# A change to a kernel

A Trainium2 kernel in raw Bass. Each change is traced through the code before it is run; then its result is given, and at the end why.

## The inputs

From the reference program:

~~~python
kernel_name = 'mk_xattn_ffn_d1_seqx_r4_5a819e'
~~~

The reference program's inputs, by name, type and shape:

~~~text
x: float32 [128, 128, 256]
ctx_1024: float32 [128, 128, 256]
L0_xattn_Wq: float32 [256, 256]
L0_xattn_bq: float32 [256]
L0_xattn_Wk: float32 [256, 256]
L0_xattn_bk: float32 [256]
L0_xattn_Wv: float32 [256, 256]
L0_xattn_bv: float32 [256]
L0_xattn_rel_emb: float32 [16, 249]
L0_ffn_gate_w: float32 [16, 256]
L0_ffn_Wg: float32 [16, 512, 256]
L0_ffn_Wu: float32 [16, 512, 256]
L0_ffn_Wd: float32 [16, 256, 512]
L0_ffn_Ws_g: float32 [512, 256]
L0_ffn_Ws_u: float32 [512, 256]
L0_ffn_Ws_d: float32 [256, 512]
~~~

## The kernel

This version passes the check below. Parts that the changes do not touch are left out, as marked.

~~~python
import concourse.bass as bass
from concourse import mybir
from contextlib import ExitStack
B, S, D = 128, 128, 256
H = 16
DK = D // H
E = 16
F = 512
CAP = S * 2 // E
P = 128
DC = D // P
FC = F // P
G = 4
GH = H // G
VW = 32
EARLY = (0, 1)
LW = 32
SCALE = -float(DK) ** -0.5
EPS = 1e-5
LOWEST = -3.0e38
MAXLEN = 125
RELS = 2 * S - 1
# ... lines 23 to 28 stand in the diff
def head_of(group, j):
    return GH * group + j
def wait(eng, sem, n):
    if not (isinstance(n, int) and n <= 0):
        eng.wait_ge(sem, n)
def count(eng, n):
    if not isinstance(n, int):
        eng.compute_val(n)
    return n
def at_least(b, n):
    return not isinstance(b, int) or b >= n
def below(b, n):
    return not isinstance(b, int) or b < n
def live(b):
    return not isinstance(b, int) or 0 <= b < B
# ... lines 44 to 48 left out
def attention_phase(nc, sem, sh, x, ctx_in, wq, wk, wv, bq, bk, bv, rel, gate, x1_d, xn_d, xT_d, lg_d, shared_w):
    with ExitStack() as ctx:
        def sb(name, shape, dt=fp32):
            return ctx.enter_context(nc.sbuf_tensor(name, shape, dt))
        ident, nbias, gate_s = sh.ident, sh.nbias, sh.gate_s
        sc0 = sb("sc0", [P, G, GH, S])
        xt = [sb(f"xt{s}", [P, D]) for s in range(8)]
        pr0 = sb("pr0", [P, G, GH, S])
        sc = [sc0, sb("sc1", [P, G, GH, S])]
        ct = [sb(f"ct{k}", [P, DC, 2, S]) for k in range(2)]
        wq_s = sb("wq_s", [P, DC, D])
        bq_s = sb("bq_s", [P, DC])
        bk_s = sb("bk_s", [P, DC])
        bv_all = sb("bv_all", [P, D])
# ... lines 63 to 68 left out
        xb = [sb(f"xb{s}", [P, D]) for s in range(4)]
        xn = [sb(f"xn{s}", [P, D]) for s in range(2)]
# ... lines 71 to 73 left out
        xT = [sb(f"xT{s}", [P, DC, P]) for s in range(2)]
        qT = [sb(f"qT{k}", [P, 2, DC, P]) for k in range(2)]
        kT = [sb(f"kT{k}", [P, DC, 2, 2, P]) for k in range(2)]
        v1 = [sb(f"v1{s}", [P, H, VW]) for s in range(2)]
        nmax = [sb(f"nmax{s}", [P, G, GH]) for s in range(2)]
        pr = [pr0, sb("pr1", [P, G, GH, S])]
        pT = [sb(f"pT{s}", [P, G, GH, S]) for s in range(2)]
        oT = [sb(f"oT{s}", [P, G, P]) for s in range(2)]
        rinv = [sb(f"rinv{s}", [P, H]) for s in range(2)]
        att = [sb(f"att{s}", [P, D]) for s in range(2)]
        x1 = sh.x1
        st2 = [sb(f"st2{s}", [P, 6]) for s in range(2)]
# ... lines 86 to 91 stand in the diff
        def halves_of(tile):
            return [tile[:, k * 2 * D:(k + 1) * 2 * D].rearrange("p (c n) -> p c n", c=DC) for k in range(2)]
        c_hi = pairs_of(sh.hi[0][0]) + pairs_of(sh.hi[1][0])
        c_lo = pairs_of(sh.lo[0][0]) + pairs_of(sh.lo[1][0])
        wk_in, wv_in = halves_of(sh.raw[2])
        wk_hi, wv_hi = halves_of(sh.hi[2][0])
        wk_lo, wv_lo = halves_of(sh.lo[2][0])
        s_ps = [bank[:, :].rearrange("p (j t) -> p j t", t=S) for bank in sh.banks]
        ring = [sh.high[:, 2 * k:2 * k + 2, :].rearrange("p a (c t) -> p (a c) t", t=P) for k in range(2)]
        front = sh.low[:, 0, :].rearrange("p (a t) -> p a t", t=P)
        k_ps = sh.low[:, 1, 0:2 * S].rearrange("p (j n) -> p j n", j=1)
        o_ps = sh.low[:, 1, :].rearrange("p (g t) -> p g t", t=P)
# ... lines 104 to 139 left out
        exp_done = [sem(f"exp_done{g}") for g in range(G)]
        less_done = [sem(f"less_done{g}") for g in range(G)]
        pt_done = [sem(f"pt_done{g}") for g in range(G)]
        pT_done = [sem(f"pT_done{g}") for g in range(G)]
        av_done = sem("av_done")
        oT_done = sem("oT_done")
        o2_done = sem("o2_done")
        rinv_done = sem("rinv_done")
        att_done = sem("att_done")
        x1_done = sem("x1_done")
        var2 = sem("var2")
        stats2 = sem("stats2")
# ... lines 152 to 157 stand in the diff
        lg_done = sem("lg_done")
        x1_st, x2_st, x2T_st, lg_st = sh.x1_st, sh.x2_st, sh.x2T_st, sh.lg_st
        def rounds(b, s, of):
            return b // of + 1 if isinstance(b, int) else (b - s % of) // of + 1
        def pair(b, s):
            return (b - s % 2) // 2
        def exps_in(g, b):
            return GH * b if g in EARLY else b
        def sync(sp, steps):
            def load_x(b, s):
                wait(sp, xn_done, b - 7)
                wait(sp, xb_done, b - 7)
# ... lines 170 to 174 left out
            def load_bias(g):
                sp.dma_start(nbias[:, g, :, :], bass.AP(rel.tensor, g * GH * RELS, [[1, P], [RELS, GH], [1, S]])
                             ).then_inc(rel_ld[g], 16)
            def load_constants(b):
                if b == -6:
                    load_bias(0)
                    sp.dma_start(bv_all[:, :], bass.AP(bv.tensor, 0, [[0, P], [1, D]])).then_inc(bv_ld, 16)
                elif b == -4:
                    load_bias(1)
                    load_bias(2)
                elif b == -3:
                    load_bias(3)
                    sp.dma_start(gate_s[:, :, 0:E], gate.rearrange("(c p) n -> p c n", p=P)).then_inc(gate_ld, 16)
# ... lines 188 to 195 stand in the diff
            def store_logits(b):
                sp.wait_ge(lg_done, b // 4 + 1 if isinstance(b, int) else (b - 3) // 4 + 1)
                sp.dma_start(lg_d[b // 4 if isinstance(b, int) else (b - 3) // 4], lg[:, :]).then_inc(lg_st, 16)
            def body(b, s):
                if isinstance(b, int) and b == -7:
                    load_x(0, 0)
                    load_ctx(0, 0)
                    load_x(1, 1)
                elif isinstance(b, int) and b == -6:
                    load_ctx(2, 2)
                elif live(b + 7):
                    load_x(b + 7, s + 7)
# ... lines 208 to 211 left out
                if isinstance(b, int) and b == B - 8:
                    for n in range(2):
                        for k in range(4):
                            sp.wait_ge(x2T_st[k], 16 * (n + 1))
                        sp.dma_start(sh.inp[n][:, :, :].rearrange("p b (c t) -> p b c t", c=DC), xT_d[:, 4 * n:4 * n + 4]
# ... lines 217 to 238 left out
        def gpsimd(pool):
            pool.memset(ident[:, :], 0.0).then_inc(sh.ident0, 1)
# ... lines 241 to 245 left out
            pool.affine_select(out=ident[:, :], in_=ident[:, :], compare_op=ALU.not_equal, fill=1.0,
# ... lines 247 to 259 left out
            def keep_residual(b, s):
                if isinstance(b, int) and b == 0:
                    pool.wait_ge(bv_ld, 16)
                pool.wait_ge(x_ld[s % 8], 16 * rounds(b, s, 8))
                wait(pool, x1_done, b - 3)
                pool.tensor_tensor(xb[s % 4][:, :], xt[s % 8][:, :], bv_all[:, :], ALU.add).then_inc(xb_done, 1)
            def less_max(b, s, g):
                pool.wait_ge(max_done[g], GH * (b + 1))
                top = nmax[s % 2][:, g, :].rearrange("p (j o) -> p j o", o=1).to_broadcast([P, GH, S])
                pool.tensor_tensor(sc[s % 2][:, g, :, :], top, sc[s % 2][:, g, :, :],
                                   ALU.subtract).then_inc(less_done[g], 1)
            def ctx_hi(b, s):
                loaded, used = count(pool, 16 * rounds(b, s, 4)), count(pool, b - 6)
                if b == 2:
                    pool.wait_ge(chi_done, 1)
                pool.wait_ge(c_ld[s // 2 % 2], loaded)
                wait(pool, v_done, used)
                pool.tensor_copy(c_hi[s // 2 % 4], ct[s // 2 % 2][:, :, :, :]).then_inc(chi_done, 1)
            def ctx_lo(b, s):
                if b == 2:
                    pool.wait_ge(clo_done, 1)
                pool.wait_ge(chi_done, pair(b, s) + 1)
                pool.tensor_tensor(c_lo[s // 2 % 4], ct[s // 2 % 2][:, :, :, :], c_hi[s // 2 % 4].bitcast(fp32),
                                   ALU.subtract).then_inc(clo_done, 1)
            def residual(b, s):
                pool.wait_ge(att_done, b + 1)
                wait(pool, x2_done, b - 1)
# ... lines 287 to 292 stand in the diff
                if live(b + 1):
                    less_max(b + 1, s + 1, 3)
                if s % 2 == 0:
                    if live(b + 4):
# ... lines 297 to 302 stand in the diff
                        inverse_root(b - 1, s - 1, stats2, mv2, rs2, eps2, rstd2)
                    if live(b + 6) and b > -6:
                        ctx_lo(b + 6, s + 6)
# ... lines 306 to 311 stand in the diff
                        inverse_root(b - 1, s - 1, stats2, mv2, rs2, eps2, rstd2)
                    if live(b + 3):
                        keep_residual(b + 3, s + 3)
            batches(body)
        def tensor(pe, steps):
            pe.wait_ge(sh.ident_made, 1)
            def raise_clock():
                for n in range(10):
                    pe.matmul(s_ps[0][:, n % GH, :], ident[:, :], ident[:, :], start=True, stop=True)
            def transposes(b, s):
                pe.wait_ge(xn_done, b + 1)
                wait(pe, qT_done, b)
                wait(pe, x2T_done, b - 4)
                for c in range(DC):
                    last = pe.transpose(front[:, c, :], xn[s % 2][:, c * P:(c + 1) * P], ident[:, :])
                last.then_inc(t_done, 1)
            def project_q(b, s):
# ... lines 329 to 331 left out
                for m in range(DC):
                    for c in range(DC):
                        last = pe.matmul(front[:, m, :], wq_s[:, c, m * P:(m + 1) * P], xT[s % 2][:, c, :],
                                         start=c == 0, stop=c == DC - 1)
                last.then_inc(q_done, 1)
            def project_k(h, s):
# ... lines 338 to 344 left out
                for n, (w, x, c) in enumerate(parts):
                    last = pe.matmul(k_ps.rearrange("p j (b t) -> p (j b) t", b=2), w[:, c, m * P:(m + 1) * P],
                                     x[s // 2 % 4][:, c, :, :], start=n == 0, stop=n == len(parts) - 1)
                last.then_inc(k_done, 1)
            def rows_T(b, s):
                pe.wait_ge(x2_done, b + 1)
                pe.wait_ge(qT_done, b + 5 if below(b, B - 4) else B)
                if not below(b, B - 4):
                    pe.wait_ge(x2T_done, b)
                for c in range(DC):
                    last = pe.transpose(front[:, DC + c, :], x2[s % 2][:, c * P:(c + 1) * P], ident[:, :])
                last.then_inc(x2t_done, 1)
            def scores(b, s):
                pe.wait_ge(qT_done, b + 1)
                pe.wait_ge(ke_done, b - s % 2 + 2)
                for c in range(DC):
                    for g in range(G):
# ... lines 362 to 364 left out
                        last = pe.matmul(s_ps[g][:, 2 * c:2 * c + 2, :], qT[s // 2 % 2][rows, s % 2, c, :],
                                         kT[s // 2 % 2][rows, c, :, s % 2, :], start=True, stop=True)
                last.then_inc(s_done, 1)
            def probs_T(b, s, g):
# ... lines 369 to 371 left out
                elif g == 2:
                    if below(b, B - 1):
# ... lines 374 to 383 left out
                for j in range(GH):
                    last = pe.transpose(ring[g % 2][:, j, :], pr[s % 2][:, g, j, :], ident[:, :])
                last.then_inc(pt_done[g], 1)
            def project_v(b, s):
# ... lines 388 to 393 left out
                for n, (x, w, c) in enumerate(parts):
                    last = pe.matmul(v_ps, x[s // 2 % 4][:, c, s % 2, :], w[:, c, :],
                                     start=n == 0, stop=n == len(parts) - 1)
                last.then_inc(v_done, 1)
            def weigh_values(b, s):
                pe.wait_ge(v1_done, b + 1)
                wait(pe, oT_done, b)
                pe.wait_ge(ke_done, b + 4 if below(b, B - 3) else B)
                for g in range(G):
                    pe.wait_ge(pT_done[g], b + 1)
                    for j in range(GH):
                        last = pe.matmul(o_ps[32 * j:32 * j + 32, g, :], v1[s % 2][:, head_of(g, j), :],
                                         pT[s % 2][:, g, j, :], start=True, stop=True)
                last.then_inc(av_done, 1)
            def outputs_back(b, s):
                pe.wait_ge(oT_done, b + 1)
                if below(b, B - 1):
# ... lines 411 to 413 left out
                for g in range(G):
                    last = pe.transpose(ring[1][:, g, :], oT[s % 2][:, g, :], ident[:, :])
                last.then_inc(o2_done, 1)
            def logits(b):
                pe.wait_ge(x2T_done, b + 1)
                pe.wait_ge(pT_done[0], b + 4 if below(b, B - 3) else B)
                if not below(b, B - 3):
# ... lines 421 to 423 left out
                for c in range(DC):
                    for j in range(4):
                        last = pe.matmul(lg_ps[LW * j:LW * j + LW, :], gate_s[:, c, :], x2T[j][:, c, :],
                                         start=c == 0, stop=c == DC - 1)
                last.then_inc(lgp_done, 1)
            def body(b, s):
# ... lines 430 to 446 left out
                if s % 4 == 2 and live(b - 3) and below(b, B):
# ... lines 448 to 452 left out
                if live(b - 2) and below(b, B + 1):
# ... lines 454 to 489 left out
        def scalar(act, steps):
# ... lines 491 to 497 left out
            def front_T(b, s):
                act.wait_ge(t_done, b + 1)
                wait(act, q_done, b - 1)
                act.activation(xT[s % 2][:, :, :], front[:, 0:DC, :], ACT.Copy).then_inc(xT_done, 1)
            def values(b, s):
                act.wait_ge(v_done, b + 1)
                wait(act, av_done, b - 1)
                act.activation(v1[s % 2][:, :, 0:DK], v_ps.rearrange("p (h d) -> p h d", d=DK),
                               ACT.Copy).then_inc(v1_done, 1)
            def logits_out(b):
                act.wait_ge(lgp_done, b // 4 + 1 if isinstance(b, int) else (b - 3) // 4 + 1)
                act.wait_ge(v_done, b + 5 if below(b, B - 4) else B)
                if at_least(b, 4):
                    act.wait_ge(lg_st, 16 * (b // 4 if isinstance(b, int) else (b - 3) // 4))
                act.activation(lg[:, :], lg_ps, ACT.Copy).then_inc(lg_done, 1)
            def rows(b, s):
# ... lines 514 to 516 left out
                if at_least(b, 4):
                    act.wait_ge(x2T_st[s % 4], 16 * (rounds(b, s, 4) - 1))
                act.activation(x2T[s % 4][:, :, :], front[:, DC:2 * DC, :], ACT.Copy).then_inc(x2T_done, 1)
# ... lines 520 to 529 left out
            def probs_out(b, s, g):
                act.wait_ge(pt_done[g], b + 1)
                wait(act, av_done, b - 1)
                act.activation(pT[s % 2][:, g, :, :], ring[g % 2][:, :, :], ACT.Copy).then_inc(pT_done[g], 1)
            def outputs(b, s):
                act.wait_ge(av_done, b + 1)
                wait(act, o2_done, b - 1)
                act.activation(oT[s % 2][:, :, :], o_ps[:, :, :], ACT.Copy).then_inc(oT_done, 1)
            def first_ctx_hi():
                act.wait_ge(c_ld[0], 16)
                act.activation(c_hi[0], ct[0][:, :, :, :], ACT.Copy).then_inc(chi_done, 1)
            def weights_hi(hi, src, ld):
                act.wait_ge(ld, 16)
                act.activation(hi, src, ACT.Copy).then_inc(whi_done, 1)
            def negate_bias(g):
                act.wait_ge(rel_ld[g], 16)
                act.activation(nbias[:, g, :, :], nbias[:, g, :, :], ACT.Copy, scale=-1.0).then_inc(nbias_done, 1)
# ... lines 547 to 616 left out
        def vector(dve, steps):
            def stats(src, b, s, st, mv, var, done):
                dve.bn_stats(st[s % 2][:, :], src[:, :]).then_inc(var, 1)
                ready = count(dve, b + 1)
                dve.wait_ge(v1_made, 5)
                dve.wait_ge(var, ready)
                dve.bn_aggr(mv[s % 2][:, :], st[s % 2][:, :]).then_inc(done, 1)
            def stats_in(b, s):
                dve.wait_ge(x_ld[s % 8], 16 * rounds(b, s, 8))
                dve.bn_stats(st1[s % 2][:, :], xt[s % 8][:, :]).then_inc(var1, 1)
                ready = count(dve, b + 1)
                dve.wait_ge(v1_made, 5)
                dve.wait_ge(var1, ready)
                dve.bn_aggr(mv1[s // 2 % 2][:, s % 2, :], st1[s % 2][:, :]).then_inc(stats1, 1)
            def norm_in(b, s):
                k = s // 2 % 2
                dve.wait_ge(rstd1, pair(b, s) + 1)
                wait(dve, t_done, b - 1)
                dve.tensor_scalar(xn[s % 2][:, :], xt[s % 8][:, :], mv1[k][:, s % 2, 0:1], rs1[k][:, s % 2, 0:1],
                                  ALU.subtract, ALU.mult).then_inc(xn_done, 1)
# ... lines 637 to 643 stand in the diff
                dve.wait_ge(q_done, b + 1)
                wait(dve, s_done, b - 3)
                dve.scalar_tensor_tensor(qT[s // 2 % 2][:, s % 2, :, :], front[:, 0:DC, :], scale[:, 0:1],
                                         bq_neg[:, :].rearrange("p (c o) -> p c o", o=1).to_broadcast([P, DC, P]),
                                         ALU.mult, ALU.add).then_inc(qT_done, 1)
            def keys(h, s):
                m = s % 2
                dve.wait_ge(k_done, h + 1)
                wait(dve, s_done, h - m - 2)
                if isinstance(h, int) and h == 0:
                    dve.wait_ge(const_dve, 3)
                dve.scalar_tensor_tensor(kT[s // 2 % 2][:, m, :, :, :].rearrange("p j b t -> p j (b t)"),
                                         k_ps.to_broadcast([P, 2, 2 * S]), bk_s[:, m:m + 1],
                                         parity[:, :].rearrange("p (j o) -> p j o", o=1).to_broadcast([P, 2, 2 * S]),
# ... lines 658 to 664 left out
            def add_bias_and_max(b, s, g):
                ready, used = count(dve, b + 1), count(dve, exps_in(g, b - 1))
                dve.wait_ge(nbias_done, g + 1)
                dve.wait_ge(s_done, ready)
                wait(dve, exp_done[g], used)
# ... lines 670 to 688 left out
            def parities():
                dve.wait_ge(sh.ident_made, 1)
                dve.wait_ge(par0, 4)
                blocks = ident[:, :].rearrange("p (a j d) -> p j a d", j=2, d=DK)
# ... lines 693 to 704 left out
            dve.memset(gate_s[:, :, E:LW], 0.0).then_inc(v1_made, 1)
# ... lines 706 to 779 left out
def ffn_phase(nc, ctx, sem, sh, xT_d, x1_d, xn_rows, lg_d, w_src, out):
    Q = 4
    R = CAP // Q
    N = R * P
    SH = B // Q
    HEAD = 14
    LAST = SH + E * Q - 1
    out_rows = out.rearrange("b t d -> (b t) d")
    def sb(name, shape, dt=fp32):
        return ctx.enter_context(nc.sbuf_tensor(name, shape, dt))
    ident = sh.ident
# ... lines 791 to 793 left out
    for s in range(2):
        hhi.append(sb(f"hhi{s}", [P, FC, N], f32r))
        hlo.append(sb(f"hlo{s}", [P, FC, N], f32r))
    res = [sb(f"res{s}", [P, Q, D]) for s in range(2)]
    logit = sb("r_logit", [P, E, S])
    ex = sb("r_exp", [P, E, S])
    score = sb("r_score", [P, E, S])
    rest = sb("r_rest", [P, E, S])
    top = sb("r_max", [P, S])
    tot = sb("r_sum", [P, S])
    inv = sb("r_inv", [P, S])
    place = sb("r_place", [P, E, CAP], u32)
    place_f = sb("r_place_f", [P, E * CAP])
    first_row = sb("r_first_row", [P, 1], u32)
# ... lines 808 to 813 stand in the diff
    yo = [sb(f"yo{s}", [P, Q, D]) for s in range(2)]
    x_ps, y_ps = sh.low, sh.high
    g_ps, u_ps = sh.banks[0:2], sh.banks[2:4]
    ident_made = sh.ident_made
    rows_made = sem("r_rows_made")
    lg_ld = sem("r_lg_ld")
    step = sem("r_step")
    soft = sem("r_soft")
    gidx_done = sem("r_gidx_done")
    x_ld = sh.x_ld
    r_ld = [sem(f"f_r_ld{s}") for s in range(2)]
# ... lines 825 to 831 stand in the diff
    gu_done = sem("f_gu_done")
    gelu_done = sem("f_gelu_done")
    hid_done = sem("f_hid_done")
    hhi_done = sem("f_hhi_done")
    hlo_done = sem("f_hlo_done")
    y_done = sem("f_y_done")
    o_done = sem("f_o_done")
    ya_done = sem("f_ya_done")
    yb_done = sem("f_yb_done")
    o_st = [sem(f"f_o_st{s}") for s in range(2)]
    y_st = [sem(f"f_y_st{s}") for s in range(2)]
    def shared_steps(eng, body):
        for n in range(HEAD):
            body(n, n % 2)
        with eng.Fori(HEAD // 2, SH // 2 - 1) as i:
            for s in range(2):
                body(2 * i + s, s)
        for n in range(SH - 2, SH):
            body(n, n % 2)
    def expert_steps(eng, body):
        for e in range(2):
            for q in range(Q):
                body(SH + Q * e + q, e, e % 2, q)
        with eng.Fori(1, E // 2 - 1) as i:
            for es in range(2):
                for q in range(Q):
                    body(SH + Q * (2 * i + es) + q, 2 * i + es, es, q)
        for e in range(E - 2, E):
            for q in range(Q):
                body(SH + Q * e + q, e, e % 2, q)
    def rounds(n, s):
        return n // 2 + 1 if isinstance(n, int) else (n - s) // 2 + 1
    def sync(sp):
        def load_tokens(n, s):
            wait(sp, xlo_done, n - 1)
            sp.dma_start(inp[s][:, :, :].rearrange("p b (c t) -> p b c t", c=DC), xT_d[:, bass.ds(n * Q, Q)]
                         ).then_inc(x_ld[s], 16)
        def load_residual(n, s):
            wait(sp, o_done, n - 1)
            sp.dma_start(res[s][:, :, :], x1_d[bass.ds(n * Q, Q)].rearrange("b t d -> t b d")
                         ).then_inc(r_ld[s], 16)
        def store(n, s):
            sp.wait_ge(o_done, n + 1)
            sp.dma_start(out[bass.ds(n * Q, Q)].rearrange("b t d -> t b d"), yo[s][:, :, :]).then_inc(o_st[s], 16)
        def load_weight(e, k):
# ... lines 877 to 882 stand in the diff
                sp.wait_ge(sh.x2_st[s], 16 * B // 2)
            for s in range(4):
                sp.wait_ge(sh.x2T_st[s], 16 * B // 4)
            sp.wait_ge(sh.lg_st, 16 * B // 4)
            sp.dma_start(logit[:, :, :], lg_d.rearrange("i (j e) t -> (i j) e t", e=LW)[:, 0:E, :]).then_inc(lg_ld, 16)
# ... lines 888 to 893 stand in the diff
                load_residual(n + 1, 1 - s)
        def remaining():
            load_routing()
# ... lines 897 to 906 stand in the diff
    def gpsimd(pool):
        pool.wait_ge(step, 1)
        pool.iota(first_row[:, :], pattern=[[0, 1]], base=0, channel_multiplier=S).then_inc(rows_made, 1)
        def indices(e, es):
            if at_least(e, 2):
                for s in range(2):
                    pool.wait_ge(xg_ld[s], 16 * R * (Q // 2) * (e - 1))
# ... lines 914 to 924 stand in the diff
                    in_offset=bass.IndirectOffsetOnAxis(ap=idx_e[es][:, q * R + r:q * R + r + 1], axis=0),
                ).then_inc(xg_ld[q % 2], 16)
        def scatter(n, e, es, q):
            ready = count(pool, n - SH + 1)
            before = count(pool, 16 * R * (Q // 2) * e)
            late = isinstance(n, int) and n >= LAST - 1
            pool.wait_ge(o_st[0], 16 * SH // 2)
            if not late:
                pool.wait_ge(ya_done, ready)
                pool.wait_ge(yb_done, ready)
            if q == 0:
                for s in range(2):
                    wait(pool, y_st[s], before)
            for r in range(R):
                if late:
                    pool.wait_ge(row_out[r % 2], 2 * (n - LAST + 1) + r // 2 + 1)
                pool.indirect_dma_start(
                    out=out_rows, in_=yo[q % 2][:, r, :], in_offset=None,
                    out_offset=bass.IndirectOffsetOnAxis(ap=idx_e[es][:, q * R + r:q * R + r + 1], axis=0),
# ... lines 944 to 947 left out
        pool.wait_ge(xlo_done, SH - 1)
        gather(SH, 0, 0, 0)
        pool.wait_ge(xlo_done, SH)
        gather(SH + 1, 0, 0, 1)
        for s in range(2):
            pool.wait_ge(o_st[s], 16 * SH // 2)
        def body(n, e, es, q):
            if q == 1 and below(e, E - 1):
                indices(e + 1, 1 - es)
            if q < Q - 2:
                gather(n + 2, e, es, q + 2)
            elif below(e, E - 1):
                gather(n + 2, e + 1, 1 - es, q + 2 - Q)
            if q > 0:
                scatter(n - 1, e, es, q - 1)
            elif at_least(e, 1):
                scatter(n - 1, e - 1, 1 - es, Q - 1)
        expert_steps(pool, body)
        scatter(SH + E * Q - 1, E - 1, 1, Q - 1)
        for s in range(2):
# ... lines 968 to 982 stand in the diff
                pe.wait_ge(xhi_done, n + 1)
            wait(pe, hid_done, FC * n + f - 1)
            for k, bank in ((0, g_ps[f % 2]), (1, u_ps[f % 2])):
                if f == 0 and weights_in is not None:
                    pe.wait_ge(sh.lo_done, weights_in + k + 1)
                parts = [(w, x, c) for c in range(DC)
                         for w, x in ((sh.hi, xhi), (sh.hi, xlo), (sh.lo, xhi))]
                for m, (w, x, c) in enumerate(parts):
                    last = pe.matmul(bank[:, :], w[k][ws][:, c * F + f * P:c * F + (f + 1) * P],
                                     x[s][:, c, :], start=m == 0, stop=m == len(parts) - 1)
            last.then_inc(gu_done, 1)
        def down(n, s, ws, weights_in, shared):
# ... lines 995 to 997 left out
            if shared or isinstance(n, int) and n == SH:
                wait(pe, o_done, n)
            else:
                pe.wait_ge(ya_done, n - SH)
                pe.wait_ge(yb_done, n - SH)
            for r in range(Q):
                last = rows(y_ps[:, r, :], s, ws, r)
            last.then_inc(y_done, 1)
        def rows(acc, s, ws, r):
            parts = [(h, w, f) for f in range(FC)
                     for h, w in ((hhi, sh.hi), (hhi, sh.lo), (hlo, sh.hi))]
            for m, (h, w, f) in enumerate(parts):
                last = pe.matmul(acc, h[s][:, f, r * P:(r + 1) * P], w[2][ws][:, f * D:(f + 1) * D],
                                 start=m == 0, stop=m == len(parts) - 1)
            return last
        def late_down(n, r):
            if r == 0:
                pe.wait_ge(hlo_done, FC * (n + 1))
            if n == LAST - 1:
                pe.wait_ge(ya_done, n - SH)
                pe.wait_ge(yb_done, n - SH)
                pe.wait_ge(xlo_done, LAST + 1)
            else:
                pe.wait_ge(row_out[r % 2], r // 2 + 1)
            rows(late_rows[r], n % 2, 1, r).then_inc(row_done, 1)
        def shared_body(n, s):
            if isinstance(n, int) and n == 0:
                return
            if isinstance(n, int) and n == 1:
                return down(0, 0, 1, 0, True)
# ... lines 1028 to 1035 stand in the diff
            if isinstance(n, int) and n == LAST:
                return last_step()
            up(n, q % 2, es, 0, 3 * (e + 1) if q == 0 else None)
            up(n, q % 2, es, 1, None)
            if q > 0:
# ... lines 1041 to 1048 stand in the diff
            up(LAST, 1, 1, 0, None)
            up(LAST, 1, 1, 1, None)
            late_down(LAST - 1, 0)
            late_down(LAST - 1, 1)
            up(LAST, 1, 1, 2, None)
            up(LAST, 1, 1, 3, None)
            late_down(LAST - 1, 2)
            late_down(LAST - 1, 3)
            for r in range(R):
                late_down(LAST, r)
        def remaining():
            shared_steps(pe, shared_body)
            expert_steps(pe, expert_body)
        steps = Steps()
        steps.up, steps.remaining = up, remaining
        return steps
    def scalar(act):
        def tokens_hi(n, s):
            act.wait_ge(x_ld[s], 16 * rounds(n, s))
            wait(act, gu_done, FC * (n - 1))
# ... lines 1069 to 1077 stand in the diff
                act.wait_ge(y_st[q % 2], 16 * R * (rounds(n - SH, q % 2) - 1))
            else:
                act.wait_ge(o_st[q % 2], 16 * SH // 2)
            act.wait_ge(we_done, e + 1)
            for r in range(R // 2):
                last = act.activation(yo[q % 2][:, r, :], y_ps[:, r, :], ACT.Copy,
                                      scale=w_e[es][:, q * R + r:q * R + r + 1])
            last.then_inc(ya_done, 1)
        def hidden(n, f):
            act.wait_ge(gu_done, FC * n + f + 1)
            wait(act, hid_done, FC * n + f - 1)
            act.activation(act_g[f % 2], g_ps[f % 2][:, :], ACT.Gelu).then_inc(gelu_done, 1)
        def hidden_hi(n, s, f):
# ... lines 1091 to 1093 left out
            act.activation(hhi[s][:, f, :], hid[f % 2], ACT.Copy).then_inc(hhi_done, 1)
        def late_row(n, r):
            q = n % 2
            act.wait_ge(row_done, R * (n - LAST + 1) + r + 1)
            act.wait_ge(we_done, E)
            act.wait_ge(y_st[q], 16 * R * (rounds(n - SH, q) - 1))
            k = (n - SH) % Q * R + r
            act.activation(yo[q][:, r, :], late_rows[r], ACT.Copy, scale=w_e[1][:, k:k + 1]).then_inc(row_out[0], 1)
# ... lines 1102 to 1104 left out
        def shared_body(n, s):
# ... lines 1106 to 1113 left out
            if below(n, SH - 1):
# ... lines 1115 to 1121 left out
        def expert_body(n, e, es, q):
# ... lines 1123 to 1132 left out
            elif at_least(e, 1):
                out_half(n - 1, e - 1, 1 - es, Q - 1)
            if below(e, E - 1) or q < Q - 1:
                slots_hi(n + 1, (q + 1) % Q)
# ... lines 1137 to 1150 left out
    def vector(dve):
        def per_token(t):
            return t[:, :].rearrange("p (o t) -> p o t", o=1).to_broadcast([P, E, S])
# ... lines 1154 to 1184 left out
        def row_numbers():
            dve.wait_ge(rows_made, 1)
            dve.wait_ge(step, 5 * E)
            dve.tensor_copy(place_f[:, :], place[:, :, :].rearrange("p e r -> p (e r)")).then_inc(step, 1)
            dve.tensor_copy(first_row_f[:, :], first_row[:, :]).then_inc(step, 1)
            dve.wait_ge(step, 5 * E + 2)
# ... lines 1191 to 1204 left out
        def weight_parts(e, es, k):
            dve.wait_ge(sh.loaded[k], 16 * (e + 2))
            if at_least(e, 1):
                dve.wait_ge(y_done, SH + Q * (e - 1))
            dve.tensor_copy(sh.hi[k][es][:, :], sh.raw[k][:, :]).then_inc(sh.hi_done, 1)
            dve.wait_ge(sh.hi_done, 3 * (e + 1) + k + 1)
            dve.tensor_tensor(sh.lo[k][es][:, :], sh.raw[k][:, :], sh.hi[k][es][:, :].bitcast(fp32),
                              ALU.subtract).then_inc(sh.lo_done, 1)
        def shares(e, es):
            wait(dve, ya_done, Q * (e - 1))
            wait(dve, yb_done, Q * (e - 1))
            dve.tensor_copy(w_e[es][:, :], wts[:, bass.ds(e, 1), :]).then_inc(we_done, 1)
        def tokens_lo(n, s):
            dve.wait_ge(xhi_done, n + 1)
            wait(dve, gu_done, FC * (n - 1))
            dve.tensor_tensor(xlo[s][:, :, :].rearrange("p c (b t) -> p c b t", t=S),
# ... lines 1221 to 1230 stand in the diff
            wait(dve, hlo_done, FC * n + f - 1)
            dve.tensor_tensor(hid[f % 2], u_ps[f % 2][:, :], act_g[f % 2],
                              ALU.mult).then_inc(hid_done, 1)
        def hidden_lo(n, s, f):
            dve.wait_ge(hhi_done, FC * n + f + 1)
            if f == 0:
                wait(dve, y_done, n - 1)
            dve.tensor_tensor(hlo[s][:, f, :], hid[f % 2], hhi[s][:, f, :].bitcast(fp32),
                              ALU.subtract).then_inc(hlo_done, 1)
        def finish(n, s):
            dve.wait_ge(y_done, n + 1)
            dve.wait_ge(r_ld[s], 16 * rounds(n, s))
            if at_least(n, 2):
                dve.wait_ge(o_st[s], 16 * (rounds(n, s) - 1))
            dve.tensor_tensor(yo[s][:, :, :], y_ps[:, :, :], res[s][:, :, :], ALU.add).then_inc(o_done, 1)
        def out_half(n, e, es, q):
            dve.wait_ge(y_done, n + 1)
            if at_least(n, SH + 2):
                dve.wait_ge(y_st[q % 2], 16 * R * (rounds(n - SH, q % 2) - 1))
            else:
                dve.wait_ge(o_st[q % 2], 16 * SH // 2)
            dve.wait_ge(we_done, e + 1)
            for r in range(R // 2, R):
                last = dve.tensor_scalar(yo[q % 2][:, r, :], y_ps[:, r, :], w_e[es][:, q * R + r:q * R + r + 1],
                                         None, ALU.mult)
            last.then_inc(yb_done, 1)
        def late_row(n, r):
            q = n % 2
            dve.wait_ge(row_done, R * (n - LAST + 1) + r + 1)
            dve.wait_ge(we_done, E)
            dve.wait_ge(y_st[q], 16 * R * (rounds(n - SH, q) - 1))
            k = (n - SH) % Q * R + r
            dve.tensor_scalar(yo[q][:, r, :], late_rows[r], w_e[1][:, k:k + 1], None, ALU.mult).then_inc(row_out[1], 1)
        def shared_body(n, s):
            if isinstance(n, int) and n == 0:
                return
            if isinstance(n, int) and n == 1:
                return finish(0, 0)
            product(n, 0)
            hidden_lo(n, s, 0)
            product(n, 1)
# ... lines 1272 to 1277 stand in the diff
            else:
                slots_lo(n + 1, 0)
            product(n, 2)
            hidden_lo(n, s, 2)
            product(n, 3)
            hidden_lo(n, s, 3)
            if isinstance(n, int):
                if 2 <= n < 5:
                    weight_parts(0, 0, n - 2)
                elif 7 <= n < 11:
                    choose(4 * (n - 7) + 2)
                elif n == 12:
                    shares(0, 0)
        def expert_body(n, e, es, q):
            s = q % 2
            final = isinstance(n, int) and n == LAST
            product(n, 0)
# ... lines 1295 to 1300 stand in the diff
                out_half(n - 1, e, es, q - 1)
            elif at_least(e, 1):
                out_half(n - 1, e - 1, 1 - es, Q - 1)
            else:
                finish(n - 1, 1)
            if below(e, E - 1) or q < Q - 1:
                slots_lo(n + 1, (q + 1) % Q)
            product(n, 2)
            hidden_lo(n, s, 2)
            product(n, 3)
            hidden_lo(n, s, 3)
            if q == 0 and below(e, E - 1):
                shares(e + 1, 1 - es)
            elif q > 0 and below(e, E - 1):
# ... lines 1315 to 1329 left out
class Shared:
    def __init__(self, nc, ctx, sem):
        def sb(name, shape, dt=fp32):
            return ctx.enter_context(nc.sbuf_tensor(name, shape, dt))
        self.ident = sb("ident", [P, P])
        self.nbias = sb("nbias", [P, G, GH, S])
# ... lines 1336 to 1344 left out
        self.x1 = [sb(f"x1{s}", [P, D]) for s in range(2)]
        self.x2 = [sb(f"x2{s}", [P, D]) for s in range(2)]
        self.x2T = [sb(f"x2T{s}", [P, DC, P]) for s in range(4)]
        self.lg = sb("lg", [P, S])
        self.x1_st = [sem(f"x1_st{s}") for s in range(2)]
        self.x2_st = [sem(f"x2_st{s}") for s in range(2)]
        self.x2T_st = [sem(f"x2T_st{s}") for s in range(4)]
        self.lg_st = sem("lg_st")
        self.inp = [sb(f"inp{s}", [P, 4, D]) for s in range(2)]
        self.xhi = [sb(f"xhi{s}", [P, DC, 4 * P], f32r) for s in range(2)]
        self.xlo = [sb(f"xlo{s}", [P, DC, 4 * P], f32r) for s in range(2)]
        self.x_ld = [sem(f"f_x_ld{s}") for s in range(2)]
        self.xhi_done = sem("f_xhi_done")
        self.xlo_done = sem("f_xlo_done")
        self.banks = [ctx.enter_context(nc.psum_tensor(f"bank{k}", [P, 4 * P], fp32)) for k in range(4)]
        self.low = ctx.enter_context(nc.psum_tensor("low", [P, DC, 4 * P], fp32))
        self.high = ctx.enter_context(nc.psum_tensor("high", [P, 4, D], fp32))
def program(nc, x, ctx_in, wq, bq, wk, bk, wv, bv, rel, gate, wg, wu, wd, sg, su, sd, out):
    x1_d = nc.dram_tensor("x1_rows", [B, S, D], fp32).ap()
    xn_d = nc.dram_tensor("normed_rows", [B, S, D], fp32).ap()
    xT_d = nc.dram_tensor("normed_rows_transposed", [P, B, DC, S], fp32).ap()
    lg_d = nc.dram_tensor("router_logits", [B // 4, 4 * LW, S], fp32).ap()
    with ExitStack() as ctx:
        def sem(name):
            return ctx.enter_context(nc.semaphore(name))
        sh = Shared(nc, ctx, sem)
        att = attention_phase(nc, sem, sh, x, ctx_in, wq, wk, wv, bq, bk, bv, rel, gate, x1_d, xn_d, xT_d, lg_d,
                              (sg, su, sd))
        ffn = ffn_phase(nc, ctx, sem, sh, xT_d, x1_d, xn_d.rearrange("b t d -> (b t) d"), lg_d, (wg, wu, wd), out)
        block = ctx.enter_context(nc.Block())
        @block.sync
        def _(sp):
            steps = ffn.sync(sp)
            att.sync(sp, steps)
            steps.remaining()
# ... lines 1380 to 1401 left out
def kernel(**inputs):
# ... lines 1403 to 1410 left out
    at = [j + n_rel if j < 0 else min(j, n_rel - 1) for j in range(MAXLEN - S, MAXLEN - S + RELS)]
    for n in ("L0_xattn_Wq", "L0_xattn_Wk"):
        laid[n] = np.ascontiguousarray(laid[n].reshape(D, G, DC, 2 * DK).transpose(0, 2, 1, 3).reshape(D, D))
# ... lines 1414 to 1416 left out
    laid[_INS[1]] = np.ascontiguousarray(laid[_INS[1]][:, :, ::-1].reshape(B // 2, 2, DC, P, S).transpose(0, 3, 2, 1, 4))
    nc = bacc.Bacc("TRN2", target_bir_lowering=False, num_devices=1)
    args = [nc.dram_tensor(f"in_{n}", laid[n].shape, mybir.dt.from_np(laid[n].dtype), kind="ExternalInput").ap()
            for n in _INS]
    out = nc.dram_tensor("out_0", (B, S, D), fp32, kind="ExternalOutput").ap()
# ... lines 1422 to 1424 left out
~~~

## The check

Each version is built for the chip and then run in the instruction-level simulator with its race detector on. The run must end, and the outputs must be finite and agree with the reference within bounds. A version can fail by a data race, a semaphore race, a deadlock, NaN or inf, wrong values, a read of memory that it has not written, or a refusal by the build. The simulator fills memory that was never written with NaN and refuses most reads of bytes that still belong to an earlier tile.

## Change 1, to the kernel above

~~~diff
--- before.py
+++ after.py
@@ -23,6 +23,7 @@
 fp32 = mybir.dt.float32
 f32r = mybir.dt.float32r
 u32 = mybir.dt.uint32
+u16 = mybir.dt.uint16
 ALU = mybir.AluOpType
 ACT = mybir.ActivationFunctionType
 AX = mybir.AxisListType
@@ -86,6 +87,7 @@
         mv2 = [sb(f"mv2{s}", [P, 2]) for s in range(2)]
         rs2 = [sb(f"rs2{s}", [P, 2]) for s in range(2)]
         x2 = sh.x2
+        x2w = [sb(f"x2w{s}", [P, D]) for s in range(2)]
         x2T, lg = sh.x2T, sh.lg
         def pairs_of(tile):
             return [tile[:, k * 2 * D:(k + 1) * 2 * D].rearrange("p (c b t) -> p c b t", c=DC, b=2) for k in range(2)]
@@ -152,6 +154,7 @@
         eps2 = sem("eps2")
         rstd2 = sem("rstd2")
         x2_done = sem("x2_done")
+        x2w_done = sem("x2w_done")
         x2t_done = sem("x2t_done")
         x2T_done = sem("x2T_done")
         lgp_done = sem("lgp_done")
@@ -188,8 +191,8 @@
             def store_rows(b, s):
                 sp.wait_ge(x1_done, b + 1)
                 sp.dma_start(x1_d[b], x1[s % 2][:, :]).then_inc(x1_st[s % 2], 16)
-                sp.wait_ge(x2_done, b + 1)
-                sp.dma_start(xn_d[b], x2[s % 2][:, :]).then_inc(x2_st[s % 2], 16)
+                sp.wait_ge(x2w_done, b + 1)
+                sp.dma_start(xn_d[b], x2w[s % 2][:, :]).then_inc(x2_st[s % 2], 16)
             def store_rows_T(b, s):
                 sp.wait_ge(x2T_done, b + 1)
                 sp.dma_start(xT_d[:, b], x2T[s % 4][:, :, :]).then_inc(x2T_st[s % 4], 16)
@@ -287,6 +290,12 @@
                 if at_least(b, 2):
                     pool.wait_ge(x1_st[s % 2], 16 * (rounds(b, s, 2) - 1))
                 pool.tensor_tensor(x1[s % 2][:, :], att[s % 2][:, :], xb[s % 4][:, :], ALU.add).then_inc(x1_done, 1)
+            def split_words(b, s):
+                pool.wait_ge(x2_done, b + 1)
+                wait(pool, x2_st[s % 2], 16 * (rounds(b, s, 2) - 1))
+                pool.tensor_copy(x2w[s % 2][:, :].bitcast(u16).rearrange("p (h d) -> p h d", h=2),
+                                 x2[s % 2][:, :].bitcast(u16).rearrange("p (d h) -> p h d", h=2)
+                                 ).then_inc(x2w_done, 1)
             def body(b, s):
                 if live(b):
                     less_max(b, s, 2)
@@ -297,6 +306,8 @@
                         first_roots(b + 4, s + 4)
                     if live(b - 1):
                         residual(b - 1, s - 1)
+                    if live(b - 2):
+                        split_words(b - 2, s - 2)
                     if live(b + 6) and b > -6:
                         ctx_hi(b + 6, s + 6)
                     if live(b - 1):
@@ -306,6 +317,8 @@
                 else:
                     if live(b - 1):
                         residual(b - 1, s - 1)
+                    if live(b - 2):
+                        split_words(b - 2, s - 2)
                     if live(b + 2):
                         keep_residual(b + 2, s + 2)
                     if live(b - 1):
@@ -637,7 +650,7 @@
             def second_norm(b, s):
                 dve.wait_ge(rstd2, b + 1)
                 wait(dve, x2t_done, b - 1)
-                wait(dve, x2_st[s % 2], 16 * (rounds(b, s, 2) - 1))
+                wait(dve, x2w_done, b - 1)
                 dve.tensor_scalar(x2[s % 2][:, :], x1[s % 2][:, :], mv2[s % 2][:, 0:1], rs2[s % 2][:, 0:1],
                                   ALU.subtract, ALU.mult).then_inc(x2_done, 1)
             def queries(b, s):
@@ -808,6 +821,8 @@
     first_row_f = sb("r_first_row_f", [P, 1])
     gidx = sb("gidx", [P, E * CAP], u32)
     wts = sb("wts", [P, E, CAP])
+    words = sb("words", [P, Q * 2 * DC, P], u16)
+    slots = sb("slots", [P, DC, N])
     idx_e = [sb(f"idx{s}", [P, CAP], u32) for s in range(2)]
     w_e = [sb(f"share{s}", [P, CAP]) for s in range(2)]
     inp, xhi, xlo = sh.inp, sh.xhi, sh.xlo
@@ -825,7 +840,8 @@
     xg_ld = [sem(f"f_xg_ld{s}") for s in range(2)]
     idx_done = sem("f_idx_done")
     we_done = sem("f_we_done")
-    xt_done = sem("f_xt_done")
+    turned = sem("f_turned")
+    joined = sem("f_joined")
     xhi_done, xlo_done = sh.xhi_done, sh.xlo_done
     row_done = sem("f_row_done")
     row_out = [sem(f"f_row_out{k}") for k in range(2)]
@@ -877,6 +893,12 @@
             sp.wait_ge(sh.lo_done, 3 * e + k + 1)
             sp.dma_start(sh.raw[k][:, :].rearrange("p (c n) -> p c n", c=DC if k < 2 else FC),
                          w_src[k][e].rearrange("(c p) n -> p c n", p=P)).then_inc(sh.loaded[k], 16)
+        def turn_words(n, q):
+            m = n - SH
+            sp.wait_ge(xg_ld[q % 2], 16 * R * rounds(m, q % 2))
+            wait(sp, joined, m)
+            sp.dma_start_transpose(words[:, :, :], inp[q % 2][:, :, :].rearrange("p r d -> p (r d)").bitcast(u16)
+                                   ).then_inc(turned, 16)
         def load_routing():
             for s in range(2):
                 sp.wait_ge(sh.x1_st[s], 16 * B // 2)
@@ -888,6 +910,8 @@
         def shared_body(n, s):
             if not isinstance(n, int) or 0 < n < SH - 2:
                 load_tokens(n + 2, s)
+            if isinstance(n, int) and n == SH - 1:
+                turn_words(SH, 0)
             if at_least(n, 1):
                 store(n - 1, 1 - s)
             if below(n, SH - 1):
@@ -897,10 +921,16 @@
             for k in range(3):
                 load_weight(0, k)
             shared_steps(sp, shared_body)
-            store(SH - 1, 1)
-            for e in range(1, E):
-                for k in range(3):
-                    load_weight(e, k)
+            for m in range(E * Q):
+                e, q = m // Q, m % Q
+                if m < E * Q - 1:
+                    turn_words(SH + m + 1, (q + 1) % Q)
+                if m == 0:
+                    store(SH - 1, 1)
+                    for k in range(3):
+                        load_weight(1, k)
+                if q > 0 and e < E - 2:
+                    load_weight(e + 2, q - 1)
         steps = Steps()
         steps.load_tokens, steps.load_residual, steps.remaining = load_tokens, load_residual, remaining
         return steps
@@ -914,11 +944,11 @@
                     pool.wait_ge(y_st[s], 16 * R * (Q // 2) * (e - 1))
             pool.tensor_copy(idx_e[es][:, :], gidx[:, bass.ds(e * CAP, CAP)]).then_inc(idx_done, 1)
         def gather(n, e, es, q):
-            ready, used = count(pool, e + 1), count(pool, n - SH - 1)
+            ready, used = count(pool, e + 1), count(pool, 16 * (n - SH - 1))
             pool.wait_ge(gidx_done, 1)
             if q == 0:
                 pool.wait_ge(idx_done, ready)
-            wait(pool, xt_done, used)
+            wait(pool, turned, used)
             for r in range(R):
                 pool.indirect_dma_start(
                     out=inp[q % 2][:, r, :], out_offset=None, in_=xn_rows,
@@ -968,15 +998,6 @@
             pool.wait_ge(y_st[s], 16 * R * E * Q // 2)
     late_rows = [y_ps[:, 0, :], y_ps[:, 2, :], x_ps[:, 0, 0:D], x_ps[:, 1, 0:D]]
     def tensor(pe):
-        def slots_T(n, q):
-            m = n - SH
-            pe.wait_ge(xg_ld[q % 2], 16 * R * rounds(m, q % 2))
-            wait(pe, xlo_done, n)
-            for r in range(R):
-                for c in range(DC):
-                    last = pe.transpose(x_ps[:, c, r * P:(r + 1) * P], inp[q % 2][:, r, c * P:(c + 1) * P],
-                                        ident[:, :])
-            last.then_inc(xt_done, 1)
         def up(n, s, ws, f, weights_in):
             if f == 0:
                 pe.wait_ge(xlo_done, n + 1)
@@ -1028,8 +1049,6 @@
             up(n, s, 1, 0, None)
             up(n, s, 1, 1, None)
             down(n - 1, 1 - s, 1, None, True)
-            if not below(n, SH - 1):
-                slots_T(n + 1, 0)
             up(n, s, 1, 2, None)
             up(n, s, 1, 3, None)
         def expert_body(n, e, es, q):
@@ -1041,8 +1060,6 @@
                 down(n - 1, (q - 1) % 2, es, 3 * (e + 1) if q == 1 else None, False)
             else:
                 down(n - 1, 1, 1 - es, None, isinstance(e, int) and e == 0)
-            if below(e, E - 1) or q < Q - 1:
-                slots_T(n + 1, (q + 1) % Q)
             up(n, q % 2, es, 2, None)
             up(n, q % 2, es, 3, None)
         def last_step():
@@ -1069,9 +1086,9 @@
             act.activation(xhi[s][:, :, :].rearrange("p c (b t) -> p c b t", t=S),
                            inp[s][:, :, :].rearrange("p b (c t) -> p c b t", c=DC), ACT.Copy).then_inc(xhi_done, 1)
         def slots_hi(n, q):
-            act.wait_ge(xt_done, n - SH + 1)
+            act.wait_ge(joined, n - SH + 1)
             wait(act, gu_done, FC * (n - 1))
-            act.activation(xhi[q % 2][:, :, :], x_ps[:, :, :], ACT.Copy).then_inc(xhi_done, 1)
+            act.activation(xhi[q % 2][:, :, :], slots[:, :, :], ACT.Copy).then_inc(xhi_done, 1)
         def out_half(n, e, es, q):
             act.wait_ge(y_done, n + 1)
             if at_least(n, SH + 2):
@@ -1221,10 +1238,19 @@
                               inp[s][:, :, :].rearrange("p b (c t) -> p c b t", c=DC),
                               xhi[s][:, :, :].bitcast(fp32).rearrange("p c (b t) -> p c b t", t=S),
                               ALU.subtract).then_inc(xlo_done, 1)
+        def join_words(n):
+            dve.wait_ge(turned, 16 * (n - SH + 1))
+            dve.wait_ge(xhi_done, n)
+            halves = words[:, :, :].rearrange("p (r h c) b -> p h c r b", h=2, c=DC)
+            for h in range(2):
+                last = dve.tensor_copy(
+                    slots[:, :, :].bitcast(u16).rearrange("p c (r b h) -> p h c r b", r=R, h=2)[:, h, :, :, :],
+                    halves[:, h, :, :, :])
+            last.then_inc(joined, 1)
         def slots_lo(n, q):
             dve.wait_ge(xhi_done, n + 1)
             wait(dve, gu_done, FC * (n - 1))
-            dve.tensor_tensor(xlo[q % 2][:, :, :], x_ps[:, :, :], xhi[q % 2][:, :, :].bitcast(fp32),
+            dve.tensor_tensor(xlo[q % 2][:, :, :], slots[:, :, :], xhi[q % 2][:, :, :].bitcast(fp32),
                               ALU.subtract).then_inc(xlo_done, 1)
         def product(n, f):
             dve.wait_ge(gelu_done, FC * n + f + 1)
@@ -1272,6 +1298,8 @@
             hidden_lo(n, s, 1)
             if isinstance(n, int):
                 routing(n)
+            if not below(n, SH - 1):
+                join_words(n + 1)
             finish(n - 1, 1 - s)
             if below(n, SH - 1):
                 tokens_lo(n + 1, 1 - s)
@@ -1295,6 +1323,8 @@
             hidden_lo(n, s, 0)
             product(n, 1)
             hidden_lo(n, s, 1)
+            if below(e, E - 1) or q < Q - 1:
+                join_words(n + 1)
             if final:
                 late_row(n - 1, 1)
             elif q > 0:
~~~

### Trace

**Step 1. The hunks in order.**
- `u16` is defined.
- `x2w`, two tiles of [P, 256] fp32, is allocated in the attention stack. `x2w_done` is new.
- `store_rows` waits on `x2w_done` and stores `x2w` to `xn_d`.
- `split_words` is added on Pool, called for b-2 after `residual(b-1)`.
- `second_norm` swaps its `x2_st` wait for `x2w_done >= b-1`.
- `words` (u16, 4096 B), `slots` (fp32, 4096 B), `turned` and `joined` are new. `xt_done` goes.
- SP gets `turn_words` (a DMA transpose) and interleaves it with weight loads.
- `gather` waits on `turned`.
- PE loses `slots_T`. `slots_hi` and `slots_lo` read `slots`, and DVE gets `join_words`.

**Step 2. Layout.** `split_words` writes u16 column h*256+d of a row from source column 2d+h. After a gather, `inp` viewed as 2048 u16 has column r*512+h*256+c*128+p. The transpose splits this into 16 blocks of 128, so block k = 4r+2h+c, partition p, column b. `"p (r h c) b -> p h c r b"` matches that with h=2, c=2, r=4. The destination index in `slots` is c*1024+r*256+2b+h, the half h of fp32 (c, r*128+b). The removed PE code put `inp[:, r, c*P+p]` at `x_ps[p, c, r*P+b]`, the same place. Halves keep their order. A u16 value stays below 2^24, so Pool and DVE copies are exact. Both DVE copies in `join_words` have a partition dimension and three free dimensions, of equal shape (2, 4, 128).

**Step 3. Does anything else read `xn_d`?** The printed readers are the gathers only. The shared expert loads `xT_d`, fed from `x2T`, which ACT copies from PE's transposes of unchanged `x2`.

**Step 4. `x2`/`x2w` hazards.** For b=0 and 1, `16*(rounds-1)` is 0 and skipped. For b=2 split waits for `x2_st[0] >= 16`, the store of batch 0. Norm b overwrites `x2[b%2]`, last read by split(b-2), whose count is b-1: exactly the new wait. PE's read is covered by `x2t_done`. The store waits for b+1. For b=127, split waits for 16*63, the store of 125.

**Step 5. Can Pool lock up there?** Body b runs residual(b-1), then split(b-2), which needs norm(b-2). That needs the inverse root of b-2, issued in Pool body b-1. Norm(b) needs split(b-2) and also inverse root b, issued in body b+1, later than the split. The x1 store of b-3 that residual(b-1) wants can follow the x2w store of b-4, whose split ran in body b-2. No cycle appears. The last split needs body B+1. The `batches` bounds are left out; PE's guard `below(b, B + 1)` at least indicates bodies past B. DVE's exact placement of `second_norm` is also left out.

**Step 6. `x2w` is not in `Shared`, so can FFN tiles overwrite it while its store flies?** Attention sizes printed sum to 95584 B before `x2w`, plus small hidden tiles. FFN: hhi/hlo 32768, res 8192, four routing tiles 32768, top/tot/inv 1536, place and place_f 2048, first rows 8, gidx and wts 2048, words and slots 8192, idx and w_e 256. So `yo` spans about 87816 to 96008, and `yo[1]` may touch `x2w[0]`. Its first writer is `finish(1, 1)`, which waits for `r_ld[1] >= 16`. In the printed structure `load_residual(1, 1)` is issued by SP in `shared_body(0)`, after `load_routing` waited for `x2_st` at 16*64 on both. The store is therefore finished first. `yo[0]` now lies over pT/oT; `finish(0)` waits for `y_done >= 1`, which PE signals after its attention reads. The same chain through `x1_st` covers `att`, which Pool read.

**Step 7. Space.** Printed and inferable shared tiles come to roughly 103680 B. With 97632 B of attention this is about 201 KB decimal, against about 208 KiB. The hidden part of `Shared` is not exact, but the margin exceeds 10 KB.

**Step 8. Operand rules of the transpose.** It is issued from SP, which the Trainium skill's DMA page requires (HWDGE only). Destination is SBUF, elements are 2 bytes, partitions 128. The page names bf16 and fp16; u16 has the same width. The page also asks for 32-byte alignment: `words` follows two 4-byte tiles, so this depends on allocator padding, which is not shown. It is a residual risk. Only SP transposes, so the silent corruption of two transposing streams does not arise.

**Step 9. Transpose hazards.** Turn m waits for `xg_ld[m%2] >= 64*rounds(m)`: 64 for m=0 and 1, 128 for m=2, 2048 for m=63. It waits for `joined >= m`, so `words` is free. Since join m-1 itself waited for `turned >= 16*m`, two turns never share the semaphore in flight. Gather m waits for `turned >= 16*(m-1)`, the turn of m-2, last reader of that `inp`. Gathers 0 and 1 keep their `xlo_done` waits of 31 and 32.

**Step 10. `slots` hazards.** Join(n) waits for `xhi_done >= n`, so ACT finished slots_hi(n-1). DVE's slots_lo(n-1) was consumed by PE's up(n-1), whose gelu products DVE has since waited for. The read after write on DVE passes through `joined`, ACT's `xhi_done` n+1, and `slots_lo`'s wait. The first of two copies has no increment but precedes the last on strict-FIFO DVE.

**Step 11. Does SP's new order deadlock?** In `shared_body(31)`, turn 0 needs gather 0, which needs tokens already split in body 29. Store 30 follows. The residual loads and stores that finish(30) wants are earlier. At m=0, turn 1 needs join 0 (DVE body 31) and gather 1. Then store(31) needs `o_done >= 32`, from expert body 32, whose join(33) needs turn 1, already issued. Loads of expert 1 need `lo_done` 4 to 6, long met. At m=1, turn 2 needs gather 2, after Pool's `o_st` wait, met by store(31). Then load_weight(2,0) waits for `lo_done >= 7`, the split of expert 1 at body q=1, which needs load(1,0). Turn 3 comes after and is wanted only in the next DVE body. At e=13, q=3 load (15,2) is the last; every expert from 2 to 15 is covered. Turn 63 is issued at m=62 and nothing at 63, matching `join_words` being skipped at LAST.

**Step 12. ACT against join.** Join comes after hidden_lo(n,1), so ACT must run hidden_hi(n,1) before slots_hi. The ACT lines above slots_hi are left out; their shape mirrors DVE's.

**Step 13. Removed PE waits.** `up` still waits for `xlo_done`. Apart from one another, which `row_out` orders, the late rows in `x_ps` now meet only old attention reads, long ordered by later waits.

**Step 14. Weighing.** No fault was followed to a failure. The riskiest new access is `yo[1]` possibly over the non-shared `x2w`, closed by `load_routing`'s `x2_st` wait ahead of `load_residual(1, 1)`. Remaining doubts are transpose alignment and the left-out placement lines. The forecast is a pass.

Verdict before the run: it passes the check (chance of passing: 81 in 100).

### Result

The version produced NaN or inf.

~~~text
NonfiniteError: x2w0 has 57 nan elements, 0.1739501953125%
~~~

## Trying a fix

The message counts NaN in `x2w0`, declared fp32: 57 of 128*256 = 32768 elements is 0.1739501953125%. `split_words` puts the 256 low halves of a row in front, so two unrelated low halves fill each of its first 128 fp32 words. Their top half is mantissa bits; about 1 in 256 has an all-ones exponent field, or about 64 of 16384 words. Their bits are intact, but change 1 stores `x2w` as fp32. Packed words must carry an integer type throughout, by declaration or by a view at each access that reads them: the same slip lies in `xn_d`, and `inp`, which the gathers fill, has to match its type in the gather. `slots` is also half-written between the two join copies. Declaring these four u32, with fp32 views wherever real numbers pass, covers a check by tensor or by access type; a cast at the store alone would leave the gather.

~~~diff
--- before.py
+++ after.py
@@ -88,5 +88,5 @@
         rs2 = [sb(f"rs2{s}", [P, 2]) for s in range(2)]
         x2 = sh.x2
-        x2w = [sb(f"x2w{s}", [P, D]) for s in range(2)]
+        x2w = [sb(f"x2w{s}", [P, D], u32) for s in range(2)]
         x2T, lg = sh.x2T, sh.lg
         def pairs_of(tile):
@@ -217,5 +217,5 @@
                         for k in range(4):
                             sp.wait_ge(x2T_st[k], 16 * (n + 1))
-                        sp.dma_start(sh.inp[n][:, :, :].rearrange("p b (c t) -> p b c t", c=DC), xT_d[:, 4 * n:4 * n + 4]
+                        sp.dma_start(sh.inp[n][:, :, :].bitcast(fp32).rearrange("p b (c t) -> p b c t", c=DC), xT_d[:, 4 * n:4 * n + 4]
                                      ).then_inc(sh.x_ld[n], 16)
                 if isinstance(b, int) and b == 0:
@@ -823,5 +823,5 @@
     wts = sb("wts", [P, E, CAP])
     words = sb("words", [P, Q * 2 * DC, P], u16)
-    slots = sb("slots", [P, DC, N])
+    slots = sb("slots", [P, DC, N], u32)
     idx_e = [sb(f"idx{s}", [P, CAP], u32) for s in range(2)]
     w_e = [sb(f"share{s}", [P, CAP]) for s in range(2)]
@@ -881,5 +881,5 @@
         def load_tokens(n, s):
             wait(sp, xlo_done, n - 1)
-            sp.dma_start(inp[s][:, :, :].rearrange("p b (c t) -> p b c t", c=DC), xT_d[:, bass.ds(n * Q, Q)]
+            sp.dma_start(inp[s][:, :, :].bitcast(fp32).rearrange("p b (c t) -> p b c t", c=DC), xT_d[:, bass.ds(n * Q, Q)]
                          ).then_inc(x_ld[s], 16)
         def load_residual(n, s):
@@ -1085,9 +1085,9 @@
             wait(act, gu_done, FC * (n - 1))
             act.activation(xhi[s][:, :, :].rearrange("p c (b t) -> p c b t", t=S),
-                           inp[s][:, :, :].rearrange("p b (c t) -> p c b t", c=DC), ACT.Copy).then_inc(xhi_done, 1)
+                           inp[s][:, :, :].bitcast(fp32).rearrange("p b (c t) -> p c b t", c=DC), ACT.Copy).then_inc(xhi_done, 1)
         def slots_hi(n, q):
             act.wait_ge(joined, n - SH + 1)
             wait(act, gu_done, FC * (n - 1))
-            act.activation(xhi[q % 2][:, :, :], slots[:, :, :], ACT.Copy).then_inc(xhi_done, 1)
+            act.activation(xhi[q % 2][:, :, :], slots[:, :, :].bitcast(fp32), ACT.Copy).then_inc(xhi_done, 1)
         def out_half(n, e, es, q):
             act.wait_ge(y_done, n + 1)
@@ -1236,5 +1236,5 @@
             wait(dve, gu_done, FC * (n - 1))
             dve.tensor_tensor(xlo[s][:, :, :].rearrange("p c (b t) -> p c b t", t=S),
-                              inp[s][:, :, :].rearrange("p b (c t) -> p c b t", c=DC),
+                              inp[s][:, :, :].bitcast(fp32).rearrange("p b (c t) -> p c b t", c=DC),
                               xhi[s][:, :, :].bitcast(fp32).rearrange("p c (b t) -> p c b t", t=S),
                               ALU.subtract).then_inc(xlo_done, 1)
@@ -1251,5 +1251,5 @@
             dve.wait_ge(xhi_done, n + 1)
             wait(dve, gu_done, FC * (n - 1))
-            dve.tensor_tensor(xlo[q % 2][:, :, :], slots[:, :, :], xhi[q % 2][:, :, :].bitcast(fp32),
+            dve.tensor_tensor(xlo[q % 2][:, :, :], slots[:, :, :].bitcast(fp32), xhi[q % 2][:, :, :].bitcast(fp32),
                               ALU.subtract).then_inc(xlo_done, 1)
         def product(n, f):
@@ -1381,5 +1381,5 @@
         self.x2T_st = [sem(f"x2T_st{s}") for s in range(4)]
         self.lg_st = sem("lg_st")
-        self.inp = [sb(f"inp{s}", [P, 4, D]) for s in range(2)]
+        self.inp = [sb(f"inp{s}", [P, 4, D], u32) for s in range(2)]
         self.xhi = [sb(f"xhi{s}", [P, DC, 4 * P], f32r) for s in range(2)]
         self.xlo = [sb(f"xlo{s}", [P, DC, 4 * P], f32r) for s in range(2)]
@@ -1392,5 +1392,5 @@
 def program(nc, x, ctx_in, wq, bq, wk, bk, wv, bv, rel, gate, wg, wu, wd, sg, su, sd, out):
     x1_d = nc.dram_tensor("x1_rows", [B, S, D], fp32).ap()
-    xn_d = nc.dram_tensor("normed_rows", [B, S, D], fp32).ap()
+    xn_d = nc.dram_tensor("normed_rows", [B, S, D], u32).ap()
     xT_d = nc.dram_tensor("normed_rows_transposed", [P, B, DC, S], fp32).ap()
     lg_d = nc.dram_tensor("router_logits", [B // 4, 4 * LW, S], fp32).ap()
~~~

The split words now travel as u32 or u16 from `x2w` through `xn_d` and `inp` to `words`, and only joined, finite values are read as fp32. Sizes, addresses, waits and counts stay as they were. New risks are a left-out reader of `inp` that lacks the fp32 view, and a fault in the transpose or its layout that the first failure hid. The patch adds no ordering, so a pass is likely. Chance of passing: 80 in 100.

The patched version passed the check.

The run confirms that integer types for the packed words clear the NaN report; the patched version was not run on a chip. It does not tell a check by tensor type from one by access type, nor test the `xn_d`, `inp` and `slots` declarations one by one, so "must carry an integer type throughout" is unproven for those three. The patch quiets the check: the same bytes move under the same waits. It gives up float screening of the split words.

## Why change 1 failed

The rule that decides comes from the check and its message: outputs must be finite, and intermediate data can fail on NaN or inf too, judged under a floating-point type even where the bytes only pass through. Whether the tile's declaration or the access supplies that type is not settled by the runs. Before the change, `store_rows` moved `x2` itself and the gathers brought whole fp32 values into `inp`, so every word had its own exponent.

On a chip (not run), the DMA page makes a same-dtype DMA a plain copy and the Pool copy is u16, so the bits would likely survive: only the checker objects.

The trace in hindsight. Step 2 stopped short. It followed the bytes correctly and said, truly as far as it goes, "A u16 value stays below 2^24, so Pool and DVE copies are exact". That treats the halves only as integers. The type under which the store, the DRAM rows and the gather handle them was never asked about. `x2w = [sb(f"x2w{s}", [P, D]) ...]` defaults to fp32, and `xn_d` is allocated as fp32, while the check lists NaN or inf as a failure.

Steps 4 and 9 passed the store and the gathered `inp` with order checks alone. Step 14 named the possible overlap of `yo[1]` with `x2w` as the riskiest new access, and it was not. The transpose alignment and placement doubts of steps 8 and 14 did not stop the patched version, which passed with the same waits.

To carry over. When a change packs 16-bit pieces of different floats into a tile or DRAM tensor, read one packed word under the type that each store and gather uses: if that is fp32, low halves in the exponent field give NaN or inf about once in 256 words, and a finiteness check will see it.
